# A change to a kernel

A Trainium2 kernel in Tile for eight cores. Each change is traced through the code before it is run; then its result is given, and at the end why.

## The inputs

From the reference program:

~~~python
kernel_name = 'mk_metaformer_d1_conv_nchw384_r4_7182b7'
~~~

The reference program's inputs, by name, type and shape, before any split over the cores:

~~~text
x: bfloat16 [32, 96, 56, 56]
L0_conv_Wf: bfloat16 [384, 96]
L0_conv_bf: bfloat16 [384]
L0_conv_Wv: bfloat16 [384, 96]
L0_conv_bv: bfloat16 [384]
L0_conv_Wp: bfloat16 [96, 384]
L0_conv_bp: bfloat16 [96]
L0_conv_sim_alpha: bfloat16 [1]
L0_conv_sim_beta: bfloat16 [1]
L0_ffn_W1: bfloat16 [384, 96]
L0_ffn_b1: bfloat16 [384]
L0_ffn_W2: bfloat16 [96, 384]
L0_ffn_b2: bfloat16 [96]
~~~

## The kernel

This version passes the check below.

~~~python
import ml_dtypes
import numpy as np
import concourse.bass as bass
import concourse.tile as tile
from concourse import mybir
from concourse.libnrt import PhysicalAddress, get_dma_mask_from_physical, logical_to_physical_core_id
BF = mybir.dt.bfloat16
F32 = mybir.dt.float32
I32 = mybir.dt.int32
AF = mybir.ActivationFunctionType
OP = mybir.AluOpType
X = mybir.AxisListType.X
NR = 8
NT = 1568
NQ = 784
TW = 112
GROUPS = list(range(8))
MAGIC = 0x5F3759DF
def input_shard_spec():
    return {"x": (None, None, "hbm", None)}
def _bf_table():
    cols = {}
    parts = []
    at = 0
    def put(name, arr):
        nonlocal at
        full = np.zeros((128, arr.shape[1]), np.float32)
        full[: arr.shape[0]] = arr
        cols[name] = (at, at + arr.shape[1])
        at += arr.shape[1]
        parts.append(full)
    put("ident", np.eye(128))
    pool = np.zeros((TW, 7, 16))
    for i in range(7):
        for k in range(TW):
            row, col = 4 * i + k // 28, k % 28
            pool[k, i, (row // 7) * 4 + col // 7] = 1.0
    put("pool", pool.reshape(TW, -1))
    head = np.zeros((128, 3, 8))
    for j in range(3):
        for p in range(128):
            head[p, j, (128 * j + p) // 48] = 1.0
    put("head", head.reshape(128, -1))
    sel = np.zeros((96, 55))
    sel[:, 27] = 1.0
    put("sel", sel)
    put("ones", np.ones((128, 128)))
    return np.concatenate(parts, 1).astype(ml_dtypes.bfloat16), cols
def _f32_table():
    ind1 = np.zeros((128, 76), np.float32)
    ind1[:76] = 1.0 / (76 * 96)
    ind2 = np.zeros((128, 96), np.float32)
    for o in range(95):
        for k in range(95):
            if o // 19 == k // 19:
                ind2[k, o] = 1.0 / (19 * 384)
    return np.concatenate([np.eye(128, dtype=np.float32), ind1, ind2, np.ones((128, 128), np.float32)], 1)
def _sel_table():
    t = np.zeros((8, NR, 2), np.float32)
    for p in range(8):
        for r in range(NR):
            img = 4 * r + p // 2
            g = img // 6
            lo = (4 * r) // 6
            if g < 5:
                t[p, r, g - lo] = 1.0
    return t.reshape(8, NR * 2)
def kernel(tc, ins, outs):
    nc = tc.nc
    out_d = outs[0]
    bft, bcol = _bf_table()
    cb_d = nc.inline_tensor(bft)
    cf_d = nc.inline_tensor(_f32_table())
    cs_d = nc.inline_tensor(_sel_table())
    scr = nc.dram_tensor("ln_scr", [2 * NR, 28, 56], BF, kind="Internal")
    recv = nc.dram_tensor("recv_buf", [NR, 8, 96, NT], BF, kind="Internal")
    pid_sp = nc.sync.partition_id()
    from contextlib import ExitStack
    with ExitStack() as es:
        es.enter_context(nc.allow_low_precision(reason="bf16 data"))
        es.enter_context(nc.allow_non_contiguous_dma(reason="small weights"))
        const = es.enter_context(tc.sbuf_pool(name="const", bufs=1))
        work = es.enter_context(tc.sbuf_pool(name="work", bufs=2))
        small = es.enter_context(tc.sbuf_pool(name="small", bufs=3))
        keep = es.enter_context(tc.sbuf_pool(name="keep", bufs=1))
        big = es.enter_context(tc.psum_pool(name="big", bufs=2))
        trp = es.enter_context(tc.psum_pool(name="trp", bufs=2))
        smp = es.enter_context(tc.psum_pool(name="smp", bufs=2))
        def bigt():
            return big.tile([128, 1024], F32, name="ps_big")
        def trt():
            return trp.tile([128, 1024], BF, name="ps_tr")
        def smt():
            return smp.tile([128, 512], F32, name="ps_sm")
        cb = const.tile([128, bft.shape[1]], BF, name="cb")
        nc.sync.dma_start(out=cb[:], in_=cb_d[:, :])
        c = lambda n: cb[:, bcol[n][0]:bcol[n][1]]
        ident = c("ident")
        poolind = c("pool").rearrange("p (i m) -> p i m", m=16)
        headind = c("head").rearrange("p (j h) -> p j h", h=8)
        sel = c("sel")
        ones = c("ones")
        def load_x(r):
            xt = small.tile([96, NT], BF, name="xt")
            q = pid_sp // 2
            src = ins["x"][bass.ds(q + 4 * r, 1), :, :, :].rearrange("o c h w -> (o c) (h w)")
            nc.sync.dma_start(out=xt[:], in_=src)
            return xt
        xts = [None] * NR
        xts[0] = load_x(0)
        wf = const.tile([48, 8, 97], BF, name="wf")
        wv = const.tile([48, 8, 97], BF, name="wv")
        nc.sync.dma_start(out=wf[:, :, 0:96], in_=ins["L0_conv_Wf"][:, :].rearrange("(h p) c -> p h c", p=48))
        nc.scalar.dma_start(out=wf[:, :, 96], in_=ins["L0_conv_bf"][:].rearrange("(h p) -> p h", p=48))
        cf = const.tile([128, 128 + 76 + 96 + 128], F32, name="cf")
        nc.sync.dma_start(out=cf[:], in_=cf_d[:, :])
        identf, ind1, ind2, onesf = cf[:, 0:128], cf[:, 128:204], cf[:, 204:300], cf[:, 300:428]
        nc.sync.dma_start(out=wv[:, :, 0:96], in_=ins["L0_conv_Wv"][:, :].rearrange("(h p) c -> p h c", p=48))
        nc.scalar.dma_start(out=wv[:, :, 96], in_=ins["L0_conv_bv"][:].rearrange("(h p) -> p h", p=48))
        wp = const.tile([96, 384], BF, name="wp")
        nc.sync.dma_start(out=wp[:], in_=ins["L0_conv_Wp"][:, :])
        w1 = const.tile([76, 5, 96], BF, name="w1")
        nc.sync.dma_start(out=w1[:], in_=ins["L0_ffn_W1"][0:380, :].rearrange("(g p) c -> p g c", p=76))
        w2 = const.tile([96, 384], BF, name="w2")
        nc.sync.dma_start(out=w2[:], in_=ins["L0_ffn_W2"][:, :])
        W1T = const.tile([97, 384], BF, name="W1T")
        nc.scalar.dma_start(out=W1T[96:97, :], in_=ins["L0_ffn_b1"][:].unsqueeze(0))
        vec = const.tile([128, 4], BF, name="vec")
        nc.scalar.dma_start(out=vec[0:96, 0:1], in_=ins["L0_conv_bp"][:].unsqueeze(1))
        nc.scalar.dma_start(out=vec[0:96, 1:2], in_=ins["L0_ffn_b2"][:].unsqueeze(1))
        nc.scalar.dma_start(out=vec[:, 2:3], in_=ins["L0_conv_sim_alpha"][:].unsqueeze(0).to_broadcast([128, 1]))
        nc.scalar.dma_start(out=vec[:, 3:4], in_=ins["L0_conv_sim_beta"][:].unsqueeze(0).to_broadcast([128, 1]))
        selt = const.tile([128, NR * 2], F32, name="selt")
        nc.sync.dma_start(out=selt[:], in_=cs_d[bass.ds(pid_sp, 1), :].to_broadcast([128, NR * 2]))
        bp = const.tile([96, 1], F32, name="bp")
        nc.vector.tensor_copy(bp[:], vec[0:96, 0:1])
        b2 = const.tile([96, 1], F32, name="b2")
        nc.vector.tensor_copy(b2[:], vec[0:96, 1:2])
        alpha = const.tile([128, 1], F32, name="alpha")
        nc.vector.tensor_copy(alpha[:], vec[:, 2:3])
        hbeta = const.tile([128, 1], F32, name="hbeta")
        nc.vector.tensor_scalar(hbeta[:], vec[:, 3:4], 0.5, None, op0=OP.mult)
        NB = 2
        xnq = [const.tile([97, NT + 16], BF, name=f"xnq{i}") for i in range(NB)]
        xnT = [const.tile([112, 14 * 98 + 32], BF, name=f"xnT{i}") for i in range(NB)]
        sqb = [const.tile([128, 3, NT + 16], BF, name=f"sqb{i}") for i in range(NB)]
        tnb = [const.tile([97, NT], BF, name=f"tnb{i}") for i in range(NR)]
        bdb = [const.tile([97, 1032], BF, name=f"bdb{i}") for i in range(2)]
        pmb = [const.tile([128, 128], BF, name=f"pmb{i}") for i in range(2)]
        for i in range(NB):
            nc.gpsimd.memset(xnq[i][:, NT:], 0.0)
            nc.gpsimd.memset(xnq[i][96:97, :], 1.0)
            nc.gpsimd.memset(xnT[i][:, 13 * 98:], 0.0)
            nc.gpsimd.memset(xnT[i][:, :].rearrange("p (a b) -> p a b", b=2)[:, 48:686:49, 1], 0.0)
            nc.gpsimd.memset(sqb[i][:, :, NT:], 0.0)
            nc.gpsimd.memset(bdb[i][:], 0.0)
            nc.gpsimd.memset(pmb[i][:, 96:], 0.0)
        for i in range(NR):
            nc.gpsimd.memset(tnb[i][96:97, :], 1.0)
        WfT = const.tile([97, 384], BF, name="WfT")
        Qm = const.tile([97, 8, 128], BF, name="Qm")
        MT = const.tile([97, 8, 97], BF, name="MT")
        W2T = const.tile([128, 3, 96], BF, name="W2T")
        def center(w, np_, ng, name):
            s = small.tile([np_, ng], F32, name=f"cs_{name}")
            nc.vector.tensor_reduce(s[:], w, axis=X, op=OP.add)
            nc.vector.tensor_scalar(s[:], s[:], -1.0 / 96, None, op0=OP.mult)
            nc.vector.tensor_tensor(w, w, s[:].unsqueeze(2).to_broadcast([np_, ng, 96]), op=OP.add)
        center(wf[:, :, 0:96], 48, 8, "wf")
        tr = trt()
        for h in range(8):
            nc.tensor.transpose(tr[0:97, h * 48:h * 48 + 48], wf[:, h, :], ident[0:48, 0:48])
        nc.scalar.copy(WfT[:], tr[0:97, 0:384])
        ps = bigt()
        for h in range(8):
            nc.tensor.matmul(ps[0:97, h * 128:h * 128 + 97], wf[:, h, :], wf[:, h, :], start=True, stop=True)
        nc.gpsimd.memset(Qm[:], 0.0)
        nc.scalar.copy(Qm[:, :, 0:97], ps[0:97, :].rearrange("p (h c) -> p h c", h=8)[:, :, 0:97])
        def prep_v():
            center(wv[:, :, 0:96], 48, 8, "wv")
            tr = trt()
            for h in range(8):
                nc.tensor.transpose(tr[0:48, h * 96:h * 96 + 96], wp[:, h * 48:h * 48 + 48], ident[0:96, 0:96])
            wpT = const.tile([48, 8, 96], BF, name="wpT")
            nc.scalar.copy(wpT[:].rearrange("p h o -> p (h o)"), tr[0:48, 0:768])
            ps = bigt()
            for h in range(8):
                nc.tensor.matmul(ps[0:97, h * 128:h * 128 + 96], wv[:, h, :], wpT[:, h, :], start=True, stop=True)
            nc.gpsimd.memset(MT[:, :, 96:97], 0.0)
            nc.gpsimd.memset(MT[96:97, :, 96:97], 1.0)
            nc.scalar.copy(MT[:, :, 0:96], ps[0:97, :].rearrange("p (h c) -> p h c", h=8)[:, :, 0:96])
        def prep_ffn():
            rs1 = small.tile([76, 5], F32, name="rs1")
            nc.vector.tensor_reduce(rs1[:], w1[:], axis=X, op=OP.add)
            ps = smt()
            nc.tensor.matmul(ps[0:76, 0:5], ind1[0:76, :], rs1[:], start=True, stop=True)
            mn1 = small.tile([76, 5], F32, name="mn1")
            nc.vector.tensor_copy(mn1[:], ps[0:76, 0:5])
            z1 = work.tile([76, 5, 96], F32, name="z1", bufs=1)
            nc.vector.tensor_tensor(z1[:], w1[:], mn1[:].unsqueeze(2).to_broadcast([76, 5, 96]), op=OP.subtract)
            s1 = const.tile([76, 5, 96], BF, name="s1w")
            nc.scalar.activation(s1[:], z1[:], AF.Sign)
            center(s1[:], 76, 5, "w1")
            tr = trt()
            for g in range(5):
                nc.tensor.transpose(tr[0:96, g * 76:g * 76 + 76], s1[:, g, :], ident[0:76, 0:76])
            nc.scalar.copy(W1T[0:96, 0:380], tr[0:96, 0:380])
            nc.vector.memset(W1T[0:96, 380:384], 0.0)
            rs2 = small.tile([96, 1], F32, name="rs2")
            nc.vector.tensor_reduce(rs2[:], w2[:], axis=X, op=OP.add)
            ps = smt()
            nc.tensor.matmul(ps[0:96, 0:1], ind2[0:96, :], rs2[:], start=True, stop=True)
            mn2 = small.tile([96, 1], F32, name="mn2")
            nc.vector.tensor_scalar(mn2[:], ps[0:96, 0:1], -1.0, None, op0=OP.mult)
            s2 = const.tile([96, 384], BF, name="s2w")
            nc.scalar.activation(s2[:], w2[:], AF.Sign, bias=mn2[:])
            tr = trt()
            for j in range(3):
                nc.tensor.transpose(tr[:, j * 96:j * 96 + 96], s2[:, j * 128:j * 128 + 128], ident[0:96, 0:96])
            nc.scalar.copy(W2T[:].rearrange("p j o -> p (j o)"), tr[:, 0:288])
            nc.vector.memset(W2T[:, :, 95:96], 0.0)
        def rsqrt(v, shape, name, out=None):
            n = shape
            y = small.tile(n, F32, name=f"rq_y{name}")
            a = small.tile(n, F32, name=f"rq_a{name}")
            full = tuple(slice(None) for _ in n)
            vi, yi = v.bitcast(I32), y[full].bitcast(I32)
            nc.vector.tensor_scalar(yi, vi, 1, None, op0=OP.logical_shift_right)
            nc.vector.tensor_scalar(yi, yi, -1.0, float(MAGIC), op0=OP.mult, op1=OP.add)
            for it in range(2):
                nc.vector.tensor_tensor(a[full], y[full], y[full], op=OP.mult)
                nc.vector.scalar_tensor_tensor(a[full], a[full], -0.5, v, op0=OP.mult, op1=OP.mult)
                dst = y[full] if (it == 0 or out is None) else out
                nc.vector.scalar_tensor_tensor(dst, a[full], 1.5, y[full], op0=OP.add, op1=OP.mult)
            return y
        def ln_bcast(src, slot, eps, eng):
            sq = work.tile([96, NT], BF, name="lnsq")
            eng.tensor_tensor(sq[:], src, src, op=OP.mult)
            st = smt()
            for k, a in enumerate((src, sq[:])):
                for j in range(28):
                    nc.tensor.matmul(st[0:28, k * 56:k * 56 + 56], sel[0:96, 27 - j:55 - j],
                                     a[:, j * 56:j * 56 + 56], start=j == 0, stop=j == 27)
            m2 = small.tile([28, 56], F32, name="m2")
            nc.scalar.activation(m2[:], st[0:28, 0:56], AF.Square, scale=1.0 / 96)
            v = small.tile([28, 56], F32, name="var")
            nc.vector.scalar_tensor_tensor(v[:], st[0:28, 56:112], 1.0 / 96, m2[:], op0=OP.mult, op1=OP.subtract)
            nc.vector.tensor_scalar(v[:], v[:], 0.0, eps, op0=OP.max, op1=OP.add)
            rb = small.tile([28, 56], BF, name="rbf")
            rsqrt(v[:], [28, 56], "ln", out=rb[:])
            nc.sync.dma_start(out=scr[slot, :, :], in_=rb[:])
            bc = work.tile([96, NT], BF, name="lnbc")
            nc.sync.dma_start(out=bc[:], in_=scr[slot, :, :].rearrange("a b -> (a b)").unsqueeze(0).to_broadcast([96, NT]))
            return bc
        def mm784(ps, M, lhsT, rhs, **kw):
            nc.tensor.matmul(ps[0:M, 0:512], lhsT, rhs[:, 0:512], **kw)
            nc.tensor.matmul(ps[0:M, 512:784], lhsT, rhs[:, 512:784], **kw)
        def local_max(pm, np_, name):
            m = small.tile([np_, 1], F32, name=f"lm_{name}")
            nc.vector.tensor_reduce(m[:], pm, axis=X, op=OP.max)
            ps = smt()
            nc.tensor.transpose(ps[0:1, 0:np_], m[:], identf[0:np_, 0:np_])
            o = keep.tile([1, 1], F32, name=f"lmo_{name}")
            nc.vector.tensor_reduce(o[:], ps[0:1, 0:np_], axis=X, op=OP.max)
            return o
        e1 = [keep.tile([1, 8, 1], F32, name=f"e1_{r}") for r in range(NR)]
        e2 = [keep.tile([1, 8, 1], F32, name=f"e2_{r}") for r in range(NR)]
        SG1 = keep.tile([128, 5], F32, name="SG1")
        SG2 = keep.tile([128, 5], F32, name="SG2")
        tts, y2s = [None] * NR, [None] * NR
        def stage_a1(r):
            xt = xts[r]
            bc = ln_bcast(xt[:], 2 * r, 1e-6, nc.gpsimd)
            xq = xnq[r % NB]
            v = lambda a: a.rearrange("c (a q b) -> c q a b", q=2, b=28)
            for q in range(2):
                nc.vector.tensor_tensor(xq[0:96, q * NQ:(q + 1) * NQ].rearrange("c (a b) -> c a b", b=28),
                                        v(xt[:])[:, q], v(bc[:])[:, q], op=OP.mult)
            xT = xnT[r % NB]
            for q in range(2):
                tr = trt()
                for i in range(7):
                    k = (7 * q + i) * TW
                    nc.tensor.transpose(tr[:, i * 98:i * 98 + 97], xq[0:97, k:k + 128], ident[0:97, 0:97])
                nc.scalar.copy(xT[:, 7 * q * 98:(7 * q + 7) * 98].rearrange("p (i c) -> p i c", c=98)[:, :, 0:97],
                               tr[0:112, 0:686].rearrange("p (i c) -> p i c", c=98)[:, :, 0:97])
            sq = sqb[r % NB]
            for j in range(3):
                for s in range(2):
                    ps = bigt()
                    mm784(ps, 128, WfT[:, j * 128:(j + 1) * 128], xq[0:97, s * NQ:(s + 1) * NQ], start=True, stop=True)
                    nc.scalar.activation(sq[:, j, s * NQ:(s + 1) * NQ], ps[:, 0:784], AF.Square)
            ps = smt()
            for q in range(2):
                for i in range(7):
                    k = (7 * q + i) * 98
                    nc.tensor.matmul(ps[:, q * 16:q * 16 + 16], xT[:, k:k + 128], poolind[0:112, i, :],
                                     start=i == 0, stop=i == 6)
            xp = small.tile([97, 32], BF, name="xp")
            nc.scalar.activation(xp[:], ps[0:97, 0:32], AF.Copy, scale=1.0 / 49)
            ps = smt()
            for h in range(8):
                nc.tensor.matmul(ps[:, h * 32:h * 32 + 32], Qm[:, h, :], xp[:], start=True, stop=True)
            gs = small.tile([97, 8, 32], F32, name="gs")
            nc.scalar.copy(gs[:].rearrange("p h m -> p (h m)"), ps[0:97, 0:256])
            prod = small.tile([97, 32, 8], BF, name="prod")
            nc.vector.tensor_tensor(prod[:].rearrange("p m h -> p h m"), gs[:],
                                    xp[:].unsqueeze(1).to_broadcast([97, 8, 32]), op=OP.mult)
            ps = smt()
            for q in range(2):
                nc.tensor.matmul(ps[:, q:q + 1], prod[:, q * 16:q * 16 + 16, :].rearrange("p m h -> p (m h)"),
                                 ones[0:97, 0:1], start=True, stop=True)
            ssq = small.tile([128, 2], F32, name="ssq")
            nc.vector.tensor_scalar(ssq[:], ps[:, 0:2], 1e-24, None, op0=OP.max)
            rs = rsqrt(ssq[:], [128, 2], "g")
            D = small.tile([128, 2, 128], F32, name="D")
            for q in range(2):
                nc.vector.tensor_scalar(D[:, q, :], identf, rs[:, q:q + 1], alpha[:], op0=OP.mult, op1=OP.mult)
            ps = smt()
            nc.tensor.matmul(ps[:, 0:256], onesf, D[:].rearrange("p q k -> p (q k)"), start=True, stop=True)
            gt = small.tile([97, 32, 8], mybir.dt.float16, name="gt")
            nc.vector.tensor_tensor(gt[:], gs[:].rearrange("p h m -> p m h"),
                                    ps[0:97, 0:256].rearrange("p (m h) -> p m h", h=8), op=OP.mult)
            ps = smt()
            for i in range(14):
                for j in range(3):
                    nc.tensor.matmul(ps[:, i * 8:i * 8 + 8], sq[:, j, i * TW:i * TW + 128], headind[:, j, :],
                                     start=j == 0, stop=j == 2)
            nv = small.tile([112, 112], F32, name="nv")
            nc.vector.tensor_scalar(nv[:], ps[0:112, 0:112], 1e-24, None, op0=OP.max)
            rn = rsqrt(nv[:], [112, 112], "n")
            return xp, gt, rn
        def stage_a2(r, xp, gt, rn):
            xq, xT, xt = xnq[r % NB], xnT[r % NB], xts[r]
            tt = keep.tile([96, NT], BF, name=f"tt{r}")
            tts[r] = tt
            for q in range(2):
                L = bigt()
                for i in range(7):
                    k = (7 * q + i) * TW
                    nc.tensor.matmul(L[:, i * 128:i * 128 + 128], xq[0:97, k:k + 128],
                                     gt[:, q * 16:q * 16 + 16, :].rearrange("p m h -> p (m h)"), start=True, stop=True)
                Lv = L[0:112, 0:896].rearrange("p (i m h) -> p i m h", m=16, h=8)
                mx = small.tile([112, 7, 8], F32, name="mx")
                nc.vector.tensor_reduce(mx[:], Lv.rearrange("p i m h -> p i h m"), axis=X, op=OP.max)
                co = small.tile([112, 56], F32, name="co")
                nc.vector.tensor_tensor(co[:], mx[:].rearrange("p i h -> p (i h)"), rn[:, q * 56:q * 56 + 56], op=OP.mult)
                th = small.tile([112, 56], F32, name="th")
                nc.scalar.activation(th[:], co[:], AF.Tanh, scale=0.5, bias=hbeta[0:112, :])
                sim = small.tile([112, 7, 8], BF, name="sim")
                nc.vector.tensor_scalar(sim[:].rearrange("p i h -> p (i h)"), th[:], 0.5, 0.5, op0=OP.mult, op1=OP.add)
                mk = work.tile([112, 7, 16, 8], BF, name="mk")
                nc.vector.tensor_tensor(mk[:], Lv, mx[:].unsqueeze(2).to_broadcast([112, 7, 16, 8]), op=OP.is_equal)
                S = work.tile([112, 7, 16, 8], BF, name="S")
                nc.gpsimd.tensor_tensor(S[:], mk[:], sim[:].unsqueeze(2).to_broadcast([112, 7, 16, 8]), op=OP.mult)
                Sf = S[:].rearrange("p i m h -> p i (m h)")
                ps = smt()
                for i in range(7):
                    k = (7 * q + i) * 98
                    nc.tensor.matmul(ps[:, 0:128], xT[:, k:k + 128], Sf[:, i, :], start=i == 0, stop=i == 6)
                bd = bdb[q]
                bdv = bd[:].rearrange("p (h k) -> p h k", k=129)[:, :, 0:128].rearrange("p h (m e) -> p h m e", e=8)[:, :, :, 0]
                nc.vector.tensor_tensor(bdv, ps[0:97, 0:128].rearrange("p (m h) -> p h m", h=8),
                                        xp[:, q * 16:q * 16 + 16].unsqueeze(1).to_broadcast([97, 8, 16]), op=OP.add)
                tr = trt()
                for i in range(7):
                    nc.tensor.transpose(tr[:, i * TW:i * TW + TW], Sf[:, i, :], ident[0:112, 0:112])
                ST = work.tile([128, NQ], BF, name="ST")
                nc.scalar.copy(ST[:], tr[:, 0:NQ])
                ps = smt()
                for h in range(8):
                    nc.tensor.matmul(ps[:, 0:97], bd[:, h * 128:h * 128 + 128], MT[:, h, :], start=h == 0, stop=h == 7)
                ri = small.tile([128, 1], F32, name="ri")
                nc.vector.reciprocal(ri[:], ps[:, 96:97])
                pm = pmb[q]
                nc.scalar.activation(pm[:, 0:96], ps[:, 0:96], AF.Copy, scale=ri[:])
                ps = bigt()
                mm784(ps, 128, pm[:], ST[:], start=True, stop=True)
                v = lambda a: a.rearrange("c (a q b) -> c q a b", q=2, b=28)[:, q]
                nc.vector.scalar_tensor_tensor(v(tt[:]), ps[0:96, 0:784].rearrange("c (a b) -> c a b", b=28), bp[:],
                                               v(xt[:]), op0=OP.add, op1=OP.add)
        def stage_a3(r, cc):
            tt = tts[r]
            bc = ln_bcast(tt[:], 2 * r + 1, 1e-5, nc.gpsimd)
            tn = tnb[r]
            nc.gpsimd.tensor_tensor(tn[0:96, :], tt[:], bc[:], op=OP.mult)
            pm = small.tile([128, 6], F32, name="pm1")
            for j in range(3):
                for s in range(2):
                    ps = bigt()
                    mm784(ps, 128, W1T[:, j * 128:(j + 1) * 128], tn[:, s * NQ:(s + 1) * NQ], start=True, stop=True)
                    nc.vector.tensor_reduce(pm[:, 2 * j + s:2 * j + s + 1], ps[:, 0:784], axis=X, op=OP.max,
                                            apply_absolute_value=True)
            o = local_max(pm[:], 128, f"a{r}")
            inc = cc.remote_dma_broadcast_einops(e1[r][:], o[:], remote_sem=cc.sems[r], repeat="R p f -> S p R f")
            cc.wait_inc(cc.sems[r], inc, acquire=[e1[r][:]])
        def group_scale(g, e, SG, name):
            pieces = []
            lo, hi = 12 * g, 12 * g + 12
            for r in range(NR):
                a, b = max(lo, 8 * r), min(hi, 8 * r + 8)
                if a < b:
                    pieces.append((r, a - 8 * r, b - 8 * r))
            t = small.tile([1, 4], F32, name=f"gm_{name}")
            for k, (r, a, b) in enumerate(pieces):
                nc.vector.tensor_reduce(t[:, k:k + 1], e[r][:, a:b, 0], axis=X, op=OP.max)
            gm = small.tile([1, 4], F32, name=f"gs_{name}")
            nc.vector.tensor_reduce(gm[:, 0:1], t[:, 0:len(pieces)], axis=X, op=OP.max)
            nc.vector.tensor_scalar(gm[:, 1:2], gm[:, 0:1], 1e-5, None, op0=OP.add)
            nc.vector.tensor_scalar(gm[:, 2:3], gm[:, 0:1], 1e-30, None, op0=OP.max)
            rc = small.tile([1, 2], F32, name=f"gr_{name}")
            nc.vector.reciprocal(rc[:], gm[:, 1:3])
            nc.vector.tensor_scalar(rc[:, 1:2], rc[:, 1:2], 128.0 - 1e-5, None, op0=OP.mult)
            sc = small.tile([1, 1], F32, name=f"gc_{name}")
            nc.vector.scalar_tensor_tensor(sc[:], rc[:, 0:1], 128.0, rc[:, 1:2], op0=OP.mult, op1=OP.min)
            ps = smt()
            nc.tensor.matmul(ps[:, 0:1], onesf[0:1, :], sc[:], start=True, stop=True)
            nc.vector.tensor_copy(SG[:, g:g + 1], ps[:, 0:1])
        def round_scale(r, SG, name):
            lo, hi = (4 * r) // 6, (4 * r + 3) // 6
            if lo == hi:
                return SG[:, lo:lo + 1]
            t = small.tile([128, 1], F32, name=f"rsc_{name}")
            nc.vector.tensor_scalar(t[:], SG[:, lo:lo + 1], selt[:, 2 * r:2 * r + 1], None, op0=OP.mult)
            if hi < 5:
                nc.vector.scalar_tensor_tensor(t[:], SG[:, hi:hi + 1], selt[:, 2 * r + 1:2 * r + 2], t[:],
                                               op0=OP.mult, op1=OP.add)
            return t[:]
        def stage_b(r, cc):
            s1 = round_scale(r, SG1, "b")
            tn = tnb[r]
            hq = work.tile([128, 3, NT], BF, name="hq")
            y2 = keep.tile([96, NT], BF, name=f"y2_{r}")
            y2s[r] = y2
            pm = small.tile([96, 2], F32, name="pm2")
            for s in range(2):
                for j in range(3):
                    ps = bigt()
                    mm784(ps, 128, W1T[:, j * 128:(j + 1) * 128], tn[:, s * NQ:(s + 1) * NQ], start=True, stop=True)
                    nc.scalar.activation(hq[:, j, s * NQ:(s + 1) * NQ], ps[:, 0:784], AF.Gelu, scale=s1)
                ps = bigt()
                for j in range(3):
                    mm784(ps, 96, W2T[:, j, :], hq[:, j, s * NQ:(s + 1) * NQ], start=j == 0, stop=j == 2)
                nc.scalar.activation(y2[:, s * NQ:(s + 1) * NQ], ps[0:96, 0:784], AF.Identity, bias=b2[:])
                nc.vector.tensor_reduce(pm[:, s:s + 1], y2[:, s * NQ:(s + 1) * NQ], axis=X, op=OP.max,
                                        apply_absolute_value=True)
            o = local_max(pm[:], 96, f"b{r}")
            sem = cc.sems[NR + r]
            inc = cc.remote_dma_broadcast_einops(e2[r][:], o[:], remote_sem=sem, repeat="R p f -> S p R f")
            cc.wait_inc(sem, inc, acquire=[e2[r][:]])
        def stage_c(r, cc):
            s2 = round_scale(r, SG2, "c")
            ot = y2s[r]
            nc.vector.tensor_scalar(ot[:], y2s[r][:], s2[0:96], None, op0=OP.mult)
            nc.vector.tensor_tensor(ot[:], ot[:], tts[r][:], op=OP.add)
            sem = cc.sems[2 * NR + r]
            for arm in tc.SwitchCoreId([mybir.EngineType.Pool], n=128):
                rank = arm.logical % 8
                pa0 = None
                me = arm.pa
                root = PhysicalAddress.from_phys(logical_to_physical_core_id(arm.logical - rank), node_id=arm.node_id_4)
                if rank:
                    mask = get_dma_mask_from_physical(me.phys, root.phys)
                    cc.remote_dma(recv[r, rank, :, :], ot[:], remote_sem=sem, pid=root.pnc, routing_id=root.rid,
                                  dma_engine_mask=mask)
                else:
                    tot = 0
                    for k in range(1, 8):
                        ph = logical_to_physical_core_id(arm.logical + k)
                        tot += bin(get_dma_mask_from_physical(ph, me.phys)).count("1")
                    cc.wait_inc(sem, tot, acquire=[recv[r, :, :, :]])
            dst = out_d[4 * r, :, 0:28, :].rearrange("c h w -> c (h w)")
            nc.sync.dma_start(out=dst, in_=ot[:], cond=pid_sp == 0)
            for k in range(1, 8):
                img, half = 4 * r + k // 2, k % 2
                dst = out_d[img, :, 28 * half:28 * half + 28, :].rearrange("c h w -> c (h w)")
                nc.sync.dma_start(out=dst, in_=recv[r, k, :, :], cond=pid_sp == 0)
        with tc.collective(replica_groups=[GROUPS], sems=3 * NR,
                           shared_outs=[*[e[:] for e in e1], *[e[:] for e in e2], recv[:, :, :, :]]) as cc:
            done1 = {2: [0], 3: [1, 2], 5: [3], 6: [4, 5], 8: [6, 7]}
            gdone = {2: 0, 3: 1, 5: 2, 6: 3, 8: 4}
            cdone = {0: [], 1: [0, 1], 2: [2], 3: [3, 4], 4: [5], 5: [6, 7]}
            c2 = {3: [(0, [0]), (1, [1, 2])], 6: [(2, [3]), (3, [4, 5])], 8: [(4, [6, 7])]}
            for r in range(NR):
                if r + 1 < NR:
                    xts[r + 1] = load_x(r + 1)
                st = stage_a1(r)
                if r == 0:
                    prep_v()
                stage_a2(r, *st)
                if r == 0:
                    prep_ffn()
                stage_a3(r, cc)
                n = r + 1
                if n in gdone:
                    group_scale(gdone[n], e1, SG1, "1")
                    for b in done1[n]:
                        stage_b(b, cc)
                if n in c2:
                    for g, rounds in c2[n]:
                        group_scale(g, e2, SG2, "2")
                        for b in rounds:
                            stage_c(b, cc)
~~~

## The check

Each version is built for the chip and then run in the instruction-level simulator with its race detector on. The run must end, and the outputs must be finite and agree with the reference within bounds. A version can fail by a data race, a semaphore race, a deadlock, NaN or inf, wrong values, a read of memory that it has not written, or a refusal by the build. The simulator fills memory that was never written with NaN and refuses most reads of bytes that still belong to an earlier tile. Tile gives a tile its slot at its first write; tiles of one tag take their slots in the order in which the code first writes them, while other ready work may be reordered; a deadlock over slots is found when the kernel is built.

## Change 1, to the kernel above

~~~diff
--- before.py
+++ after.py
@@ -16,6 +16,7 @@
 TW = 112
 GROUPS = list(range(8))
 MAGIC = 0x5F3759DF
+NTN = 6
 def input_shard_spec():
     return {"x": (None, None, "hbm", None)}
 def _bf_table():
@@ -84,12 +85,11 @@
         small = es.enter_context(tc.sbuf_pool(name="small", bufs=3))
         keep = es.enter_context(tc.sbuf_pool(name="keep", bufs=1))
         big = es.enter_context(tc.psum_pool(name="big", bufs=2))
-        trp = es.enter_context(tc.psum_pool(name="trp", bufs=2))
-        smp = es.enter_context(tc.psum_pool(name="smp", bufs=2))
+        smp = es.enter_context(tc.psum_pool(name="smp", bufs=4))
         def bigt():
             return big.tile([128, 1024], F32, name="ps_big")
         def trt():
-            return trp.tile([128, 1024], BF, name="ps_tr")
+            return smp.tile([128, 512], F32, name="ps_sm")[:].bitcast(BF)
         def smt():
             return smp.tile([128, 512], F32, name="ps_sm")
         cb = const.tile([128, bft.shape[1]], BF, name="cb")
@@ -101,7 +101,7 @@
         sel = c("sel")
         ones = c("ones")
         def load_x(r):
-            xt = small.tile([96, NT], BF, name="xt")
+            xt = keep.tile([96, NT], BF, name=f"xt{r}")
             q = pid_sp // 2
             src = ins["x"][bass.ds(q + 4 * r, 1), :, :, :].rearrange("o c h w -> (o c) (h w)")
             nc.sync.dma_start(out=xt[:], in_=src)
@@ -144,7 +144,7 @@
         xnq = [const.tile([97, NT + 16], BF, name=f"xnq{i}") for i in range(NB)]
         xnT = [const.tile([112, 14 * 98 + 32], BF, name=f"xnT{i}") for i in range(NB)]
         sqb = [const.tile([128, 3, NT + 16], BF, name=f"sqb{i}") for i in range(NB)]
-        tnb = [const.tile([97, NT], BF, name=f"tnb{i}") for i in range(NR)]
+        tnb = [const.tile([97, NT], BF, name=f"tnb{i}") for i in range(NTN)]
         bdb = [const.tile([97, 1032], BF, name=f"bdb{i}") for i in range(2)]
         pmb = [const.tile([128, 128], BF, name=f"pmb{i}") for i in range(2)]
         for i in range(NB):
@@ -155,7 +155,7 @@
             nc.gpsimd.memset(sqb[i][:, :, NT:], 0.0)
             nc.gpsimd.memset(bdb[i][:], 0.0)
             nc.gpsimd.memset(pmb[i][:, 96:], 0.0)
-        for i in range(NR):
+        for i in range(NTN):
             nc.gpsimd.memset(tnb[i][96:97, :], 1.0)
         WfT = const.tile([97, 384], BF, name="WfT")
         Qm = const.tile([97, 8, 128], BF, name="Qm")
@@ -233,8 +233,8 @@
                 dst = y[full] if (it == 0 or out is None) else out
                 nc.vector.scalar_tensor_tensor(dst, a[full], 1.5, y[full], op0=OP.add, op1=OP.mult)
             return y
-        def ln_bcast(src, slot, eps, eng):
-            sq = work.tile([96, NT], BF, name="lnsq")
+        def ln_bcast(src, slot, eps, eng, nm):
+            sq = work.tile([96, NT], BF, name="lnsq" + nm)
             eng.tensor_tensor(sq[:], src, src, op=OP.mult)
             st = smt()
             for k, a in enumerate((src, sq[:])):
@@ -249,7 +249,7 @@
             rb = small.tile([28, 56], BF, name="rbf")
             rsqrt(v[:], [28, 56], "ln", out=rb[:])
             nc.sync.dma_start(out=scr[slot, :, :], in_=rb[:])
-            bc = work.tile([96, NT], BF, name="lnbc")
+            bc = work.tile([96, NT], BF, name="lnbc" + nm)
             nc.sync.dma_start(out=bc[:], in_=scr[slot, :, :].rearrange("a b -> (a b)").unsqueeze(0).to_broadcast([96, NT]))
             return bc
         def mm784(ps, M, lhsT, rhs, **kw):
@@ -268,14 +268,19 @@
         SG1 = keep.tile([128, 5], F32, name="SG1")
         SG2 = keep.tile([128, 5], F32, name="SG2")
         tts, y2s = [None] * NR, [None] * NR
+        bc1, bc2, a1out = [None] * NR, [None] * NR, [None] * NR
+        def stage_a0(r):
+            bc1[r] = ln_bcast(xts[r][:], 2 * r, 1e-6, nc.gpsimd, "a")
+            yield
         def stage_a1(r):
             xt = xts[r]
-            bc = ln_bcast(xt[:], 2 * r, 1e-6, nc.gpsimd)
+            bc = bc1[r]
             xq = xnq[r % NB]
             v = lambda a: a.rearrange("c (a q b) -> c q a b", q=2, b=28)
             for q in range(2):
                 nc.vector.tensor_tensor(xq[0:96, q * NQ:(q + 1) * NQ].rearrange("c (a b) -> c a b", b=28),
                                         v(xt[:])[:, q], v(bc[:])[:, q], op=OP.mult)
+            yield
             xT = xnT[r % NB]
             for q in range(2):
                 tr = trt()
@@ -284,12 +289,16 @@
                     nc.tensor.transpose(tr[:, i * 98:i * 98 + 97], xq[0:97, k:k + 128], ident[0:97, 0:97])
                 nc.scalar.copy(xT[:, 7 * q * 98:(7 * q + 7) * 98].rearrange("p (i c) -> p i c", c=98)[:, :, 0:97],
                                tr[0:112, 0:686].rearrange("p (i c) -> p i c", c=98)[:, :, 0:97])
+                yield
             sq = sqb[r % NB]
-            for j in range(3):
-                for s in range(2):
-                    ps = bigt()
-                    mm784(ps, 128, WfT[:, j * 128:(j + 1) * 128], xq[0:97, s * NQ:(s + 1) * NQ], start=True, stop=True)
-                    nc.scalar.activation(sq[:, j, s * NQ:(s + 1) * NQ], ps[:, 0:784], AF.Square)
+            def squares():
+                for j in range(3):
+                    for s in range(2):
+                        ps = bigt()
+                        mm784(ps, 128, WfT[:, j * 128:(j + 1) * 128], xq[0:97, s * NQ:(s + 1) * NQ], start=True, stop=True)
+                        nc.scalar.activation(sq[:, j, s * NQ:(s + 1) * NQ], ps[:, 0:784], AF.Square)
+                        yield
+            sqg = squares()
             ps = smt()
             for q in range(2):
                 for i in range(7):
@@ -298,11 +307,15 @@
                                      start=i == 0, stop=i == 6)
             xp = small.tile([97, 32], BF, name="xp")
             nc.scalar.activation(xp[:], ps[0:97, 0:32], AF.Copy, scale=1.0 / 49)
+            next(sqg)
+            yield
             ps = smt()
             for h in range(8):
                 nc.tensor.matmul(ps[:, h * 32:h * 32 + 32], Qm[:, h, :], xp[:], start=True, stop=True)
             gs = small.tile([97, 8, 32], F32, name="gs")
             nc.scalar.copy(gs[:].rearrange("p h m -> p (h m)"), ps[0:97, 0:256])
+            next(sqg)
+            yield
             prod = small.tile([97, 32, 8], BF, name="prod")
             nc.vector.tensor_tensor(prod[:].rearrange("p m h -> p h m"), gs[:],
                                     xp[:].unsqueeze(1).to_broadcast([97, 8, 32]), op=OP.mult)
@@ -310,9 +323,13 @@
             for q in range(2):
                 nc.tensor.matmul(ps[:, q:q + 1], prod[:, q * 16:q * 16 + 16, :].rearrange("p m h -> p (m h)"),
                                  ones[0:97, 0:1], start=True, stop=True)
+            next(sqg)
+            yield
             ssq = small.tile([128, 2], F32, name="ssq")
             nc.vector.tensor_scalar(ssq[:], ps[:, 0:2], 1e-24, None, op0=OP.max)
             rs = rsqrt(ssq[:], [128, 2], "g")
+            next(sqg)
+            yield
             D = small.tile([128, 2, 128], F32, name="D")
             for q in range(2):
                 nc.vector.tensor_scalar(D[:, q, :], identf, rs[:, q:q + 1], alpha[:], op0=OP.mult, op1=OP.mult)
@@ -321,6 +338,8 @@
             gt = small.tile([97, 32, 8], mybir.dt.float16, name="gt")
             nc.vector.tensor_tensor(gt[:], gs[:].rearrange("p h m -> p m h"),
                                     ps[0:97, 0:256].rearrange("p (m h) -> p m h", h=8), op=OP.mult)
+            for _ in sqg:
+                yield
             ps = smt()
             for i in range(14):
                 for j in range(3):
@@ -329,12 +348,13 @@
             nv = small.tile([112, 112], F32, name="nv")
             nc.vector.tensor_scalar(nv[:], ps[0:112, 0:112], 1e-24, None, op0=OP.max)
             rn = rsqrt(nv[:], [112, 112], "n")
-            return xp, gt, rn
-        def stage_a2(r, xp, gt, rn):
+            a1out[r] = (xp, gt, rn)
+            yield
+        def stage_a2(r, q):
+            xp, gt, rn = a1out[r]
             xq, xT, xt = xnq[r % NB], xnT[r % NB], xts[r]
-            tt = keep.tile([96, NT], BF, name=f"tt{r}")
-            tts[r] = tt
-            for q in range(2):
+            tt = tts[r] = xt
+            if True:
                 L = bigt()
                 for i in range(7):
                     k = (7 * q + i) * TW
@@ -349,11 +369,13 @@
                 nc.scalar.activation(th[:], co[:], AF.Tanh, scale=0.5, bias=hbeta[0:112, :])
                 sim = small.tile([112, 7, 8], BF, name="sim")
                 nc.vector.tensor_scalar(sim[:].rearrange("p i h -> p (i h)"), th[:], 0.5, 0.5, op0=OP.mult, op1=OP.add)
+                yield
                 mk = work.tile([112, 7, 16, 8], BF, name="mk")
                 nc.vector.tensor_tensor(mk[:], Lv, mx[:].unsqueeze(2).to_broadcast([112, 7, 16, 8]), op=OP.is_equal)
                 S = work.tile([112, 7, 16, 8], BF, name="S")
                 nc.gpsimd.tensor_tensor(S[:], mk[:], sim[:].unsqueeze(2).to_broadcast([112, 7, 16, 8]), op=OP.mult)
                 Sf = S[:].rearrange("p i m h -> p i (m h)")
+                yield
                 ps = smt()
                 for i in range(7):
                     k = (7 * q + i) * 98
@@ -367,6 +389,7 @@
                     nc.tensor.transpose(tr[:, i * TW:i * TW + TW], Sf[:, i, :], ident[0:112, 0:112])
                 ST = work.tile([128, NQ], BF, name="ST")
                 nc.scalar.copy(ST[:], tr[:, 0:NQ])
+                yield
                 ps = smt()
                 for h in range(8):
                     nc.tensor.matmul(ps[:, 0:97], bd[:, h * 128:h * 128 + 128], MT[:, h, :], start=h == 0, stop=h == 7)
@@ -374,16 +397,22 @@
                 nc.vector.reciprocal(ri[:], ps[:, 96:97])
                 pm = pmb[q]
                 nc.scalar.activation(pm[:, 0:96], ps[:, 0:96], AF.Copy, scale=ri[:])
+                yield
                 ps = bigt()
                 mm784(ps, 128, pm[:], ST[:], start=True, stop=True)
                 v = lambda a: a.rearrange("c (a q b) -> c q a b", q=2, b=28)[:, q]
                 nc.vector.scalar_tensor_tensor(v(tt[:]), ps[0:96, 0:784].rearrange("c (a b) -> c a b", b=28), bp[:],
                                                v(xt[:]), op0=OP.add, op1=OP.add)
+                yield
+        def stage_l2(r):
+            bc2[r] = ln_bcast(tts[r][:], 2 * r + 1, 1e-5, nc.gpsimd, "b")
+            yield
         def stage_a3(r, cc):
             tt = tts[r]
-            bc = ln_bcast(tt[:], 2 * r + 1, 1e-5, nc.gpsimd)
-            tn = tnb[r]
+            bc = bc2[r]
+            tn = tnb[r % NTN]
             nc.gpsimd.tensor_tensor(tn[0:96, :], tt[:], bc[:], op=OP.mult)
+            yield
             pm = small.tile([128, 6], F32, name="pm1")
             for j in range(3):
                 for s in range(2):
@@ -391,9 +420,11 @@
                     mm784(ps, 128, W1T[:, j * 128:(j + 1) * 128], tn[:, s * NQ:(s + 1) * NQ], start=True, stop=True)
                     nc.vector.tensor_reduce(pm[:, 2 * j + s:2 * j + s + 1], ps[:, 0:784], axis=X, op=OP.max,
                                             apply_absolute_value=True)
+                    yield
             o = local_max(pm[:], 128, f"a{r}")
             inc = cc.remote_dma_broadcast_einops(e1[r][:], o[:], remote_sem=cc.sems[r], repeat="R p f -> S p R f")
             cc.wait_inc(cc.sems[r], inc, acquire=[e1[r][:]])
+            yield
         def group_scale(g, e, SG, name):
             pieces = []
             lo, hi = 12 * g, 12 * g + 12
@@ -428,26 +459,29 @@
             return t[:]
         def stage_b(r, cc):
             s1 = round_scale(r, SG1, "b")
-            tn = tnb[r]
-            hq = work.tile([128, 3, NT], BF, name="hq")
+            tn = tnb[r % NTN]
             y2 = keep.tile([96, NT], BF, name=f"y2_{r}")
             y2s[r] = y2
             pm = small.tile([96, 2], F32, name="pm2")
             for s in range(2):
+                hq = work.tile([128, 3, NQ], BF, name="hq")
                 for j in range(3):
                     ps = bigt()
                     mm784(ps, 128, W1T[:, j * 128:(j + 1) * 128], tn[:, s * NQ:(s + 1) * NQ], start=True, stop=True)
-                    nc.scalar.activation(hq[:, j, s * NQ:(s + 1) * NQ], ps[:, 0:784], AF.Gelu, scale=s1)
+                    nc.scalar.activation(hq[:, j, :], ps[:, 0:784], AF.Gelu, scale=s1)
+                    yield
                 ps = bigt()
                 for j in range(3):
-                    mm784(ps, 96, W2T[:, j, :], hq[:, j, s * NQ:(s + 1) * NQ], start=j == 0, stop=j == 2)
+                    mm784(ps, 96, W2T[:, j, :], hq[:, j, :], start=j == 0, stop=j == 2)
                 nc.scalar.activation(y2[:, s * NQ:(s + 1) * NQ], ps[0:96, 0:784], AF.Identity, bias=b2[:])
                 nc.vector.tensor_reduce(pm[:, s:s + 1], y2[:, s * NQ:(s + 1) * NQ], axis=X, op=OP.max,
                                         apply_absolute_value=True)
+                yield
             o = local_max(pm[:], 96, f"b{r}")
             sem = cc.sems[NR + r]
             inc = cc.remote_dma_broadcast_einops(e2[r][:], o[:], remote_sem=sem, repeat="R p f -> S p R f")
             cc.wait_inc(sem, inc, acquire=[e2[r][:]])
+            yield
         def stage_c(r, cc):
             s2 = round_scale(r, SG2, "c")
             ot = y2s[r]
@@ -477,27 +511,58 @@
                 nc.sync.dma_start(out=dst, in_=recv[r, k, :, :], cond=pid_sp == 0)
         with tc.collective(replica_groups=[GROUPS], sems=3 * NR,
                            shared_outs=[*[e[:] for e in e1], *[e[:] for e in e2], recv[:, :, :, :]]) as cc:
-            done1 = {2: [0], 3: [1, 2], 5: [3], 6: [4, 5], 8: [6, 7]}
-            gdone = {2: 0, 3: 1, 5: 2, 6: 3, 8: 4}
-            cdone = {0: [], 1: [0, 1], 2: [2], 3: [3, 4], 4: [5], 5: [6, 7]}
-            c2 = {3: [(0, [0]), (1, [1, 2])], 6: [(2, [3]), (3, [4, 5])], 8: [(4, [6, 7])]}
-            for r in range(NR):
-                if r + 1 < NR:
-                    xts[r + 1] = load_x(r + 1)
-                st = stage_a1(r)
-                if r == 0:
-                    prep_v()
-                stage_a2(r, *st)
-                if r == 0:
+            def weave(gens):
+                lists = []
+                live = [[g, 0, n] for g, n in gens]
+                while live:
+                    live.sort(key=lambda t: t[1] / t[2])
+                    t = live[0]
+                    try:
+                        next(t[0])
+                        t[1] += 1
+                    except StopIteration:
+                        live.remove(t)
+            def chain(*gs):
+                for g in gs:
+                    yield from g()
+            def later_b(g, rounds):
+                group_scale(g, e1, SG1, "1")
+                yield
+                for b in rounds:
+                    yield from stage_b(b, cc)
+            def later_c(g, rounds):
+                group_scale(g, e2, SG2, "2")
+                yield
+                for b in rounds:
+                    stage_c(b, cc)
+                    yield
+            def sched(t):
+                gens = []
+                c_at = {6: [(0, [0]), (1, [1, 2])], 9: [(2, [3]), (3, [4, 5])], 11: [(4, [6, 7])]}
+                b_at = {4: [(0, [0])], 5: [(1, [1, 2])], 7: [(2, [3])], 8: [(3, [4, 5])], 10: [(4, [6, 7])]}
+                for g, rounds in c_at.get(t, []):
+                    gens.append((later_c(g, rounds), 1 + len(rounds)))
+                for g, rounds in b_at.get(t, []):
+                    gens.append((later_b(g, rounds), 1 + 10 * len(rounds)))
+                if 0 <= t - 2 < NR:
+                    gens.append((stage_a3(t - 2, cc), 9))
+                if 0 <= t - 1 < NR:
+                    gens.append((chain(lambda: stage_a2(t - 1, 0), lambda: stage_l2(t - 1)) if False else stage_a2(t - 1, 0), 6))
+                    gens.append((stage_a2(t - 1, 1), 5.5))
+                if 0 <= t < NR:
+                    gens.append((stage_a1(t), 13))
+                if t + 1 < NR:
+                    gens.append((stage_a0(t + 1), 1.5))
+                weave(gens)
+                if 0 <= t - 1 < NR:
+                    for _ in stage_l2(t - 1):
+                        pass
+            for r in range(1, NR):
+                xts[r] = load_x(r)
+            for _ in stage_a0(0):
+                pass
+            prep_v()
+            for t in range(12):
+                sched(t)
+                if t == 0:
                     prep_ffn()
-                stage_a3(r, cc)
-                n = r + 1
-                if n in gdone:
-                    group_scale(gdone[n], e1, SG1, "1")
-                    for b in done1[n]:
-                        stage_b(b, cc)
-                if n in c2:
-                    for g, rounds in c2[n]:
-                        group_scale(g, e2, SG2, "2")
-                        for b in rounds:
-                            stage_c(b, cc)
~~~

### Trace

1. The hunks in order:
- `NTN = 6`.
- PSUM pool `trp` goes; `smp` has 4 bufs; `trt()` returns an F32 `ps_sm` tile bitcast to BF.
- `xt` moves from `small` (3 slots) to `keep`, one per round.
- `tnb` shrinks from 8 to 6, and its ones-row memset loop too.
- `ln_bcast` takes `nm`; tags become `lnsqa`/`lnsqb` and `lnbca`/`lnbcb`.
- New `stage_a0`, `stage_l2`; `stage_a1`, `a2`, `a3`, `b` become generators; the squares form an inner generator.
- `stage_a2` takes one `q` and sets `tt = tts[r] = xt`.
- `hq` becomes [128,3,784], one per `s`.
- The driver becomes `weave`/`sched` over t = 0..11; x loads are issued up front; `prep_v` is moved ahead of round 0 and `prep_ffn` after t = 0.

2. PSUM: `big` tiles are 4096 B, two banks, times 2 = 4 banks; `smp` is 4 × 1 = 4. The total is 8, the Trainium skill's bank count. `trt()` gives 512 F32 = 2048 B = 1024 BF columns. The widest use is `tr[:, 0:NQ]` with NQ = 784, or 768 in `prep_v`, which fits. The transposes still write a BF view from BF input, which the skill's PSUM page requires.

3. Do stale written-bits matter now that transposes and fp32 matmuls share slots? Each matmul group in `smt()` tiles opens with `start=True` or `start=j == 0`/`i == 0`/`h == 0`. The skill says that such a first matmul clears its bank × quadrants and overwrites. In `st`, group k=0 ends at j=27 before k=1 starts, and the head loop finishes j=2 for each i before the next. No open group is cleared by another. The 97-wide transposes zero column 97 of each 98-pitch block, which the copy `[:, :, 0:97]` leaves out; the next block starts at 98. Closed.

4. SBUF, per partition: `xt` in keep adds 8×3136 = 25088; `tt` removes 25088; the old `xt` removes 9408; `tnb` removes 6272; `lnsq`/`lnbc` add 4×3136 = 12544; `hq` goes from 2×9408 to 2×4704, removing 9408. The net is −12544 B, so space closes.

5. Does `tt = xt` destroy a value still wanted? Readers of raw `xt` are `ln_bcast(xts[r][:]...)` in `stage_a0(r)` at t = r−1 and the two `xq` multiplies in `stage_a1(r)` at t = r. The overwrite is in `stage_a2(r, q)` at t = r+1, later in code, so the tracked write-after-read holds. Within the overwrite, input `v(xt[:])` and output `v(tt[:])` have the same element positions, and q=0 and q=1 touch disjoint 28-column strips. The instruction has one PSUM tensor input (`ps`) and one SBUF tensor input; that is legal. Later readers (`stage_l2`, `a3`, `stage_c`) want the sum.

6. Are the names set before they are read? `bc1[t]` is set by `stage_a0(t)` in `sched(t-1)` (for 0, before the loop), read at t. `a1out[r]` is set at t = r, read at r+1. `bc2[r]` is set by the loop over `stage_l2(t - 1)` at the end of t = r+1, read by `stage_a3(r)` at r+2. `MT` from `prep_v` precedes t = 1; `W1T`, `W2T` from `prep_ffn` after t = 0 precede t = 2 and t = 4. In `squares()`, six yields are consumed by four `next(sqg)` and two passes of `for _ in sqg`, all before the head matmuls. No missing write.

7. `xnq`, `xnT`, `sqb` use r % 2. At t = 5, `stage_a1(5)` writes index 1 while `stage_a2(4)` reads index 0; at t = 6 the roles exchange. The 128-wide read at q=0, i=6 covers columns 672..799, partly of the other half, but both halves are written before the first yield of `stage_a1`. Likewise `xT` at k = 588 reads to 715; both copies precede it. The final reads end in the memset tails.

8. `tnb[r % NTN]`: `stage_a3(6)` at t = 8 rewrites slot 0; its last reader, `stage_b(0)`, is at t = 4. `stage_a3(7)` at t = 9 rewrites slot 1; `stage_b(1)` is at t = 5. At t = 8 the woven `stage_b(4)`, `(5)` read slots 4, 5. At t = 10, b(6), b(7) read 0, 1. Row 96 keeps its ones. Closed.

9. Are the group maxima complete? Group 0 reads `e1` rounds 0,1 (a3 at t = 2,3), used at 4. Group 1 reads rounds 1,2 (t = 3,4), used at 5. Group 2: rounds 3,4 (5,6), at 7. Group 3: 4,5 (6,7), at 8. Group 4: 6,7 (8,9), at 10. For `e2`: b0 at 4, b1 and b2 at 5, used at 6; b3 at 7, b4 and b5 at 8, used at 9; b6, b7 at 10, used at 11. At t = 6 `stage_c(1)` needs SG2 columns 0 and 1: weave takes the group 0 generator first (to 1/2), then group 1 (to 1/3), so both `group_scale` calls precede it. The same holds at t = 9 for columns 2 and 3.

10. Slots held over a yield: can `big` (2 slots) lock? At t ≥ 2 the code order is L for q=0, L for q=1, then a3's `ps` at progress 1/9, then `mk` for q=0 at 1/6. That third `big` tile waits for the first L, whose last reader `mk` stands later in code. Does `mk` depend on the waiting tile? It reads `Lv` and `mx` and needs an `mk` slot, whose earlier owner was freed by the previous t's `S` instruction, all earlier in code. It is ready work and can run first, so no cycle forms. The second L is freed the same way.

11. Other tags: in `smp` only the `prod` result is held over a yield, and `ssq` needs only a `small` slot; 3 of 4 remain. In code order `xp` has two live of three, `gt` and `rq_yn` one of three; `ST` and `S` two of two, one per q; `mk` and `lnbca` one of two. `hq` is used up within its own `s`, and two slots suffice.

12. Semaphores: `cc.sems[r]`, `[NR+r]`, `[2*NR+r]` stay one per round, each with one wait, and `e1`/`e2`/`recv[r]` remain separate buffers. Could rank 0's wait in `stage_c(0)` starve a peer? Peers run the same order; what their send needs, `e2` rounds 0 and 1, is broadcast before `SG2` column 0 and so before rank 0's own `ot` and arm. No cross-core cycle appears.

13. Python mechanics: the `chain(...) if False else` arm is never taken, and `lists` is unused. The final generators end through `StopIteration`. The per-`s` `hq[:, j, :]` is 784 wide, matching `mm784`.

14. No fault was found. The riskiest new access is the third `big` tile behind two held L tiles, closed by `nc.vector.tensor_tensor(mk[:], Lv, ...)` being independent of it; next is the width-changing bitcast in `trt()`, whose builder handling is not printed. The forecast is a pass.

Verdict before the run: it passes the check (chance of passing: 82 in 100).

### Result

The version passed the check.

## Why change 1 passed

A near version read memory that it had not written, or went out of bounds:

~~~text
concourse.bass_interp.WorkerFailure: Worker process crashed during simulation: 2 (exit code 1), 3 (exit code 1), 4 (exit code 1), 5 (exit code 1), 6 (exit code 1), 7 (exit code 1), 8 (exit code 1)
Worker 2 raised RuntimeError: Attempt to read data for sbuf tensor e2_1_226 (id: 51) accessed memory that's uninitialized
(The other workers' errors are in this exception's `raised`, and on stderr.)
~~~

From that version to this one:

~~~diff
--- before.py
+++ after.py
@@ -539,5 +539,5 @@
             def sched(t):
                 gens = []
-                c_at = {5: [(0, [0]), (1, [1, 2])], 8: [(2, [3]), (3, [4, 5])], 11: [(4, [6, 7])]}
+                c_at = {6: [(0, [0]), (1, [1, 2])], 9: [(2, [3]), (3, [4, 5])], 11: [(4, [6, 7])]}
                 b_at = {4: [(0, [0])], 5: [(1, [1, 2])], 7: [(2, [3])], 8: [(3, [4, 5])], 10: [(4, [6, 7])]}
                 for g, rounds in c_at.get(t, []):
~~~

The easiest place to break is the moment at which `later_c` runs `group_scale(g, e2, SG2, "2")`. Its pieces for group 0 span image halves 0 to 11, so it reads `e2[0]` and the first four entries of `e2[1]`. `e2[1]` is filled only by the broadcast at the end of `stage_b(1, cc)`, and `b_at` puts that in t = 5. Tile can order a read only after a write that the code has already issued, and of the reads of its `acquire=` buffer `cc.wait_inc` makes only those that are issued after it wait for the count.

The near version had `5: [(0, [0]), (1, [1, 2])]`. In `sched(5)` the c generators are appended before the b generators, and `weave` starts each at progress 0 in that order, so the read of `e2[1]` was issued before its broadcast and before its `cc.wait_inc`. The message names exactly that tile: `e2_1_226` "uninitialized". Its entry for t = 8 had the same form with `e2[4]`, broadcast by `stage_b(4, cc)` in t = 8 (that point was not reached).

The passing line `c_at = {6: [(0, [0]), (1, [1, 2])], 9: [(2, [3]), (3, [4, 5])], 11: [(4, [6, 7])]}` puts each use at least one t after the last needed broadcast: 5 then 6, 8 then 9, 10 then 11. The rule comes from the code's issue order and the message.

On a chip. No chip run of this version is shown, and a pass in the simulator leaves that open.

The trace in hindsight. The forecast was right. Step 9 decided it: "b1 and b2 at 5, used at 6" and the matching counts for groups 2 and 3 are the very margin the near version lacked (group 4 stood at t = 11 in both). Step 14 ranked the held `big` tiles as the riskiest access instead.

Step 10 is false in "At t ≥ 2 the code order is L for q=0, L for q=1, then a3's `ps` at progress 1/9". At t = 4 `stage_b` stands at 1/11, and at t = 5 and 8 at 1/21, at t = 7 at 1/11, so its `ps` is the third `big` tile there; at t = 9 and later there is no L. The independence of `mk` still holds.

The pass settles the doubts over `big` slots and the `trt()` bitcast in the builder.

To carry over. When a loop is rewoven into time steps, list for each reader of a broadcast buffer the step that issues its last broadcast, including a round shared by two groups, and check that the reader is issued later, not merely in the same step.
